# A change to a kernel

A Trainium2 kernel in Tile for eight cores. Each change is traced through the code before it is run; then its result is given, and at the end why.

## The inputs

From the reference program:

~~~python
kernel_name = 'mk_macaron_d2_jaxref_r8_b801ec'
~~~

The reference program's inputs, by name, type and shape, before any split over the cores:

~~~text
L0_attn_x: bfloat16 [1, 1024, 256]
L0_attn_Wq: bfloat16 [256, 256]
L0_attn_Wk: bfloat16 [64, 256]
L0_attn_Wv: bfloat16 [64, 256]
L0_attn_Wo: bfloat16 [256, 256]
L0_ffn_w_gate: bfloat16 [256, 8]
L0_ffn_w1: bfloat16 [8, 256, 512]
L0_ffn_w3: bfloat16 [8, 256, 512]
L0_ffn_w2: bfloat16 [8, 512, 256]
L1_attn_in_proj_w: bfloat16 [10272, 256]
L1_attn_conv_w: bfloat16 [6144, 1, 4]
L1_attn_conv_b: bfloat16 [6144]
L1_attn_dt_bias: bfloat16 [32]
L1_attn_A_log: bfloat16 [32]
L1_attn_D: bfloat16 [32]
L1_attn_norm_w: bfloat16 [4096]
L1_attn_out_proj_w: bfloat16 [256, 4096]
L1_ffn_w_gate: bfloat16 [256, 1024]
L1_ffn_w_up: bfloat16 [256, 1024]
L1_ffn_w_down: bfloat16 [1024, 256]
~~~

## The kernel

This version passes the check below.

~~~python
import numpy as np
import ml_dtypes
import concourse.bass as bass
from concourse import mybir
F32 = mybir.dt.float32
BF = mybir.dt.bfloat16
I32 = mybir.dt.int32
AF = mybir.ActivationFunctionType
OP = mybir.AluOpType
AX = mybir.AxisListType
ET = mybir.EngineType
GROUPS = [list(range(8))]
def input_shard_spec():
    return {}
def _tables():
    half = 4
    inv = 1.0 / (10000.0 ** (np.arange(half, dtype=np.float32) / np.float32(half)))
    ang = np.arange(1024, dtype=np.float32)[:, None] * inv[None, :].astype(np.float32)
    c, s = np.cos(ang), np.sin(ang)
    cs = np.concatenate([c, c, -s, s], axis=1).astype(np.float32)
    cs = np.concatenate([cs, cs * np.float32(8.0 ** -0.5)], axis=1)
    cs = cs.reshape(2, 8, 64, 32).transpose(1, 0, 2, 3).reshape(8, 128, 32)
    return np.ascontiguousarray(cs)
def kernel(tc, ins, outs):
    nc = tc.nc
    V, S, PE, GP, SY = nc.vector, nc.scalar, nc.tensor, nc.gpsimd, nc.sync
    out = outs[0]
    pid = nc.sync.partition_id()
    cs_d = nc.inline_tensor(_tables(), name="rope_tab")
    tri_np = np.triu(np.ones((128, 128), np.float32))
    id_d = nc.inline_tensor(np.eye(128, dtype=np.float32), name="ident_tab")
    tri_d = nc.inline_tensor(tri_np, name="tri_tab")
    low8 = np.broadcast_to(np.tril(np.ones((8, 8), np.float32), -1).reshape(1, 64), (128, 64))
    low8_d = nc.inline_tensor(np.ascontiguousarray(low8), name="low8_tab")
    hm = np.zeros((8, 128, 8), np.float32)
    for r in range(8):
        hm[r, :, (r // 4) * 4:(r // 4) * 4 + 4] = 1.0 / 512.0
    hm_d = nc.inline_tensor(hm, name="half_tab")
    from contextlib import ExitStack
    es = ExitStack()
    cp = es.enter_context(tc.tile_pool(name="const", bufs=1))
    wp = es.enter_context(tc.tile_pool(name="work", bufs=2))
    def T(shape, dt, name):
        return cp.tile(list(shape), dt, name=name)
    xs = T([128, 256], F32, "xs")
    xb = T([128, 256], BF, "xb")
    for hf in range(2):
        SY.dma_start(out=xb[hf * 64:hf * 64 + 64, :],
                     in_=ins["L0_attn_x"][0, bass.ds(pid * 64 + hf * 512, 64), :])
    identf = T([128, 128], F32, "identf")
    SY.dma_start(out=identf[:], in_=id_d[:, :])
    wgn = T([128, 2, 8], BF, "wgn")
    SY.dma_start(out=wgn[:], in_=ins["L0_ffn_w_gate"].rearrange("(k p) e -> p k e", p=128))
    low8t = T([128, 64], F32, "low8t")
    SY.dma_start(out=low8t[:], in_=low8_d[:, :])
    ms = ExitStack()
    mop = ms.enter_context(tc.tile_pool(name="moew", bufs=1))
    w1 = [mop.tile([128, 2, 512], BF, name=f"w1_{e}") for e in range(8)]
    w3 = [mop.tile([128, 2, 512], BF, name=f"w3_{e}") for e in range(8)]
    w2 = [mop.tile([128, 4, 256], BF, name=f"w2_{e}") for e in range(8)]
    def load_expert(e):
        SY.dma_start(out=w1[e][:], in_=ins["L0_ffn_w1"][e].rearrange("(k p) i -> p k i", p=128))
        SY.dma_start(out=w3[e][:], in_=ins["L0_ffn_w3"][e].rearrange("(k p) i -> p k i", p=128))
        SY.dma_start(out=w2[e][:], in_=ins["L0_ffn_w2"][e].rearrange("(m p) h -> p m h", p=128))
    for e in range(3):
        load_expert(e)
    wq_n = mop.tile([128, 2, 256], BF, name="wq_n")
    SY.dma_start(out=wq_n[:], in_=ins["L0_attn_Wq"].rearrange("(o p) e -> p o e", p=128))
    wkv_n = mop.tile([128, 256], BF, name="wkv_n")
    SY.dma_start(out=wkv_n[0:64, :], in_=ins["L0_attn_Wk"][:, :])
    SY.dma_start(out=wkv_n[64:128, :], in_=ins["L0_attn_Wv"][:, :])
    wo_n = mop.tile([128, 2, 256], BF, name="wo_n")
    SY.dma_start(out=wo_n[:], in_=ins["L0_attn_Wo"].rearrange("(o p) e -> p o e", p=128))
    cst = T([128, 32], F32, "cst")
    SY.dma_start(out=cst[:], in_=cs_d[bass.ds(pid, 1), :, :].rearrange("a p f -> (a p) f"))
    for e in range(3, 8):
        load_expert(e)
    fwg = T([128, 2, 1024], BF, "fwg")
    fwu = T([128, 2, 1024], BF, "fwu")
    fwd = T([128, 2, 4, 256], BF, "fwd")
    SY.dma_start(out=fwg[:], in_=ins["L1_ffn_w_gate"].rearrange("(k p) i -> p k i", p=128))
    SY.dma_start(out=fwu[:], in_=ins["L1_ffn_w_up"].rearrange("(k p) i -> p k i", p=128))
    SY.dma_start(out=fwd[:], in_=ins["L1_ffn_w_down"].rearrange("(b p j) h -> p b j h", b=2, j=4))
    tri = T([128, 128], F32, "tri")
    SY.dma_start(out=tri[:], in_=tri_d[:, :])
    ipw = ins["L1_attn_in_proj_w"]
    win_n = T([128, 10, 256], BF, "win_n")
    ipb = ipw[0:10240, :].rearrange("(m r p) e -> r p m e", r=8, p=128)
    SY.dma_start(out=win_n[:], in_=ipb[bass.ds(pid, 1)].rearrange("a p m e -> (a p) m e"))
    wdt_n = T([4, 256], BF, "wdt_n")
    dtb = ipw[10240:10272, :].rearrange("(i r) e -> r i e", r=8)
    SY.dma_start(out=wdt_n[:], in_=dtb[bass.ds(pid, 1)].rearrange("a i e -> (a i) e"))
    cw_n = T([128, 6, 4], BF, "cw_n")
    SY.dma_start(out=cw_n[:], in_=ins["L1_attn_conv_w"].rearrange("(m r p) o k -> r p m (o k)", r=8, p=128)
                 [bass.ds(pid, 1)].rearrange("a p m k -> (a p) m k"))
    cb_n = T([128, 6], BF, "cb_n")
    with nc.allow_non_contiguous_dma(reason="small"):
        SY.dma_start(out=cb_n[:], in_=ins["L1_attn_conv_b"].rearrange("(m r p) -> r p m", r=8, p=128)
                     [bass.ds(pid, 1)].rearrange("a p m -> (a p) m"))
        nw_n = T([128, 4], BF, "nw_n")
        SY.dma_start(out=nw_n[:], in_=ins["L1_attn_norm_w"].rearrange("(m r p) -> r p m", r=8, p=128)
                     [bass.ds(pid, 1)].rearrange("a p m -> (a p) m"))
        hv_n = T([128, 3, 4], BF, "hv_n")
        for n, key in enumerate(["L1_attn_dt_bias", "L1_attn_A_log", "L1_attn_D"]):
            SY.dma_start(out=hv_n[:, n, :], in_=ins[key].rearrange("(i r) -> r i", r=8)
                         [bass.ds(pid, 1)].to_broadcast([128, 4]))
    wou_n = T([128, 2, 4, 128], BF, "wou_n")
    opb = ins["L1_attn_out_proj_w"].rearrange("(o q) (i r p) -> r q o i p", q=128, r=8, p=128)
    for o in range(2):
        SY.dma_start(out=wou_n[:, o, :, :], in_=opb[bass.ds(pid, 1), :, o].rearrange("a q i p -> (a q) i p"))
    hmt = T([128, 8], F32, "hmt")
    SY.dma_start(out=hmt[:], in_=hm_d[bass.ds(pid, 1), :, :].rearrange("a p f -> (a p) f"))
    V.tensor_copy(out=xs[:], in_=xb[:])
    identb = T([128, 128], BF, "identb")
    V.tensor_copy(out=identb[:], in_=identf[:])
    wgf = T([128, 2, 8], F32, "wgf")
    V.tensor_copy(out=wgf[:], in_=wgn[:])
    nhalf = T([128, 1], F32, "nhalf")
    GP.memset(nhalf[:], -0.5)
    def layernorm(x, tag):
        st = wp.tile([128, 6], F32, name=f"st_{tag}", tag="st")
        mv = wp.tile([128, 2], F32, name=f"mv_{tag}", tag="mv")
        ve = wp.tile([128, 1], F32, name=f"ve_{tag}", tag="ve")
        r = wp.tile([128, 1], F32, name=f"rs_{tag}", tag="rstd")
        V.bn_stats(out=st[:], in_=x)
        V.bn_aggr(out=mv[:], in_=st[:])
        V.tensor_scalar(out=ve[:], in0=mv[:, 1:2], scalar1=1e-5, scalar2=None, op0=OP.add)
        GP.tensor_tensor(out=r[:], in0=ve[:], in1=nhalf[:], op=OP.pow)
        xn = wp.tile([128, 256], F32, name=f"xn_{tag}", tag="xn")
        V.tensor_scalar(out=xn[:], in0=x, scalar1=mv[:, 0:1], scalar2=r[:], op0=OP.subtract, op1=OP.mult)
        return xn
    def ln_T(x, psp, tag, want_f32=False, want_lo=False):
        xn = layernorm(x, tag)
        tp = psp.tile([128, 2, 128], F32, name=f"lnT_{tag}", tag="misc")
        for k in range(2):
            PE.transpose(tp[:, k, :], xn[:, k * 128:(k + 1) * 128], identf[:])
        xT = wp.tile([128, 2, 128], BF, name=f"xT_{tag}", tag="xT")
        V.tensor_copy(out=xT[:], in_=tp[:])
        if want_lo:
            xTl = wp.tile([128, 2, 128], BF, name=f"xTl_{tag}", tag="xTl")
            V.tensor_tensor(out=xTl[:], in0=tp[:], in1=xT[:], op=OP.subtract)
            return xT, xTl
        if not want_f32:
            return xT, None
        xTf = wp.tile([128, 2, 128], F32, name=f"xTf_{tag}", tag="xTf")
        S.copy(out=xTf[:], in_=tp[:])
        return xT, xTf
    wqkvT = mop.tile([128, 2, 384], BF, name="wqkvT")
    woT = mop.tile([128, 2, 256], BF, name="woT")
    def prep_att(psw):
        for k in range(2):
            t = psw.tile([128, 3, 128], BF, name=f"wqk{k}", tag="misc")
            for o in range(2):
                PE.transpose(t[:, o, :], wq_n[:, o, k * 128:(k + 1) * 128], identb[:])
            PE.transpose(t[:, 2, :], wkv_n[:, k * 128:(k + 1) * 128], identb[:])
            V.tensor_copy(out=wqkvT[:, k, :], in_=t[:].rearrange("p a b -> p (a b)"))
        t = psw.tile([128, 2, 2, 128], BF, name="wot", tag="misc")
        for k in range(2):
            for o in range(2):
                PE.transpose(t[:, k, o, :], wo_n[:, o, k * 128:(k + 1) * 128], identb[:])
        V.tensor_copy(out=woT[:], in_=t[:].rearrange("p k a b -> p k (a b)"))
    def moe(x_in, tag, extra=None):
        x_out = T([128, 256], F32, f"xmoe_{tag}")
        with tc.psum_pool(name=f"ps_moe{tag}", bufs=2, reuse_waits="tile") as psp:
            xT, xTf = ln_T(x_in, psp, f"moe{tag}", True)
            lg = psp.tile([128, 8], F32, name=f"lg{tag}", tag="misc")
            for k in range(2):
                PE.matmul(lg[:], lhsT=xTf[:, k, :], rhs=wgf[:, k, :], start=k == 0, stop=k == 1)
            th = wp.tile([128, 8], F32, name=f"th{tag}", tag="r8a")
            S.activation(out=th[:], in_=lg[:], func=AF.Tanh, scale=1.0 / 30.0)
            nm = wp.tile([128, 1], F32, name=f"nm{tag}", tag="r1a")
            V.tensor_reduce(out=nm[:], in_=th[:], axis=AX.X, op=OP.max)
            V.tensor_scalar(out=nm[:], in0=nm[:], scalar1=-15.0, scalar2=None, op0=OP.mult)
            ex = wp.tile([128, 8], F32, name=f"ex{tag}", tag="r8b")
            sm = wp.tile([128, 1], F32, name=f"sm{tag}", tag="r1b")
            tt = wp.tile([128, 8], F32, name=f"tt{tag}", tag="r8e")
            S.activation(out=tt[:], in_=th[:], func=AF.Tanh, scale=15.0, bias=nm[:])
            dn = wp.tile([128, 8], F32, name=f"dn{tag}", tag="r8f")
            V.tensor_scalar(out=dn[:], in0=tt[:], scalar1=-1.0, scalar2=1.0, op0=OP.mult, op1=OP.add)
            V.reciprocal(out=dn[:], in_=dn[:])
            V.scalar_tensor_tensor(out=ex[:], in0=tt[:], scalar=1.0, in1=dn[:], op0=OP.add, op1=OP.mult)
            V.tensor_reduce(out=sm[:], in_=ex[:], axis=AX.X, op=OP.add)
            gt = wp.tile([128, 8, 8], F32, name=f"gt{tag}", tag="r64a")
            eq = wp.tile([128, 8, 8], F32, name=f"eq{tag}", tag="r64b")
            ej = th[:].unsqueeze(1).to_broadcast([128, 8, 8])
            ei = th[:].unsqueeze(2).to_broadcast([128, 8, 8])
            V.tensor_tensor(out=gt[:], in0=ej, in1=ei, op=OP.is_gt)
            V.tensor_tensor(out=eq[:], in0=ej, in1=ei, op=OP.is_equal)
            V.tensor_tensor(out=eq[:], in0=eq[:], in1=low8t[:].rearrange("p (a b) -> p a b", a=8), op=OP.mult)
            V.tensor_tensor(out=gt[:], in0=gt[:], in1=eq[:], op=OP.add)
            rk = wp.tile([128, 8], F32, name=f"rk{tag}", tag="r8c")
            V.tensor_reduce(out=rk[:], in_=gt[:], axis=AX.X, op=OP.add)
            ri = wp.tile([128, 1], F32, name=f"ri{tag}", tag="r1c")
            V.reciprocal(out=ri[:], in_=sm[:])
            V.tensor_scalar(out=rk[:], in0=rk[:], scalar1=1.5, scalar2=0.5, op0=OP.is_lt, op1=OP.mult)
            wt = wp.tile([128, 8], F32, name=f"wt{tag}", tag="r8d")
            V.scalar_tensor_tensor(out=wt[:], in0=ex[:], scalar=ri[:], in1=rk[:], op0=OP.mult, op1=OP.mult)
            for e in range(8):
                h1 = psp.tile([128, 4, 128], F32, name=f"h1_{tag}{e}", tag="h1")
                h3 = psp.tile([128, 4, 128], F32, name=f"h3_{tag}{e}", tag="h3")
                for (h, w) in ((h1, w1[e]), (h3, w3[e])):
                    for m in range(4):
                        for k in range(2):
                            PE.matmul(h[:, m, :], lhsT=w[:, k, m * 128:(m + 1) * 128], rhs=xT[:, k, :],
                                      start=k == 0, stop=k == 1)
                sg = wp.tile([128, 4, 128], F32, name=f"sg{tag}{e}", tag="sg")
                S.activation(out=sg[:], in_=h1[:], func=AF.Silu)
                hT = wp.tile([128, 4, 128], BF, name=f"hT{tag}{e}", tag="hT")
                V.tensor_tensor(out=hT[:], in0=sg[:], in1=h3[:], op=OP.mult)
                if extra is not None and e == 5:
                    extra(psp)
                o = psp.tile([128, 256], F32, name=f"o{tag}{e}", tag="o")
                for m in range(4):
                    PE.matmul(o[:], lhsT=hT[:, m, :], rhs=w2[e][:, m, :], start=m == 0, stop=m == 3)
                V.scalar_tensor_tensor(out=x_out[:], in0=o[:], scalar=wt[:, e:e + 1],
                                       in1=x_in if e == 0 else x_out[:], op0=OP.mult, op1=OP.add)
        return x_out
    winT = T([128, 2, 10, 128], BF, "winT")
    wdtT = T([128, 2, 4], BF, "wdtT")
    woutT = T([128, 4, 256], BF, "woutT")
    dg = T([128, 6, 4, 128], BF, "dg")
    dD = T([128, 4, 128], BF, "dD")
    hvf = T([128, 3, 4], F32, "hvf")
    cwf = T([128, 6, 4], F32, "cwf")
    cbf = T([128, 6], F32, "cbf")
    nwf = T([128, 4], F32, "nwf")
    trib = T([128, 128], BF, "trib")
    tris = T([128, 128], BF, "tris")
    nA = T([128, 4], F32, "nA")
    def prep_mamba_pool():
        GP.tensor_copy(out=hvf[:], in_=hv_n[:])
        GP.tensor_copy(out=cwf[:], in_=cw_n[:])
        GP.tensor_copy(out=cbf[:], in_=cb_n[:])
        GP.tensor_copy(out=nwf[:], in_=nw_n[:])
        GP.tensor_copy(out=trib[:], in_=tri[:])
        GP.tensor_tensor(out=tris[:], in0=ones32[:], in1=tri[:], op=OP.subtract)
        for m in range(6):
            for k in range(4):
                GP.tensor_scalar(out=dg[:, m, k, :], in0=identb[:], scalar1=cwf[:, m, k:k + 1], scalar2=1.0,
                                 op0=OP.mult, op1=OP.mult)
        for i in range(4):
            GP.tensor_scalar(out=dD[:, i, :], in0=identb[:], scalar1=hvf[:, 2, i:i + 1], scalar2=1.0,
                             op0=OP.mult, op1=OP.mult)
    def prep_mamba(psw):
        for m0 in range(0, 10, 2):
            t = psw.tile([128, 2, 2, 128], BF, name=f"wint{m0}", tag="misc")
            for k in range(2):
                for m in range(2):
                    PE.transpose(t[:, k, m, :], win_n[:, m0 + m, k * 128:(k + 1) * 128], identb[:])
            S.copy(out=winT[:, :, m0:m0 + 2, :], in_=t[:])
        t = psw.tile([128, 2, 4], BF, name="wdtt", tag="misc")
        for k in range(2):
            PE.transpose(t[:, k, :], wdt_n[:, k * 128:(k + 1) * 128], identb[0:4, 0:4])
        S.copy(out=wdtT[:], in_=t[:])
        for i in range(4):
            t = psw.tile([128, 2, 128], BF, name=f"wout{i}", tag="misc")
            for o in range(2):
                PE.transpose(t[:, o, :], wou_n[:, o, i, :], identb[:])
            S.activation(out=woutT[:, i, :], in_=t[:].rearrange("p a b -> p (a b)"), func=AF.Copy,
                         scale=nwf[:, i:i + 1])
    def ffn(x_in, tag, extra=None):
        x_out = T([128, 256], F32, f"xffn_{tag}")
        with tc.psum_pool(name=f"ps_ffn{tag}", bufs=2, reuse_waits="tile") as psp:
            xT, _ = ln_T(x_in, psp, f"ffn{tag}")
            o = psp.tile([128, 256], F32, name=f"fo{tag}", tag="o")
            hs_l = []
            for b in range(2):
                g = psp.tile([128, 4, 128], F32, name=f"fg{tag}{b}", tag="h1")
                u = psp.tile([128, 4, 128], F32, name=f"fu{tag}{b}", tag="h3")
                for (h, w) in ((g, fwg), (u, fwu)):
                    for j in range(4):
                        for k in range(2):
                            PE.matmul(h[:, j, :], lhsT=w[:, k, bass.DynSlice(b * 512 + j, 128, 4)],
                                      rhs=xT[:, k, :], start=k == 0, stop=k == 1)
                sg = wp.tile([128, 4, 128], F32, name=f"fsg{tag}{b}", tag="sg")
                S.activation(out=sg[:], in_=g[:], func=AF.Silu)
                h = wp.tile([128, 4, 128], F32, name=f"fh{tag}{b}", tag="fh")
                V.tensor_tensor(out=h[:], in0=sg[:], in1=u[:], op=OP.mult)
                a = wp.tile([128, 4, 128], F32, name=f"fa{tag}{b}", tag="fa")
                S.activation(out=a[:], in_=h[:], func=AF.Abs)
                av = a[:].rearrange("p (q t) f -> p q t f", t=2)
                mx = wp.tile([128, 2, 128], F32, name=f"fmx{tag}{b}", tag="fmx")
                mn = wp.tile([128, 2, 128], F32, name=f"fmn{tag}{b}", tag="fmn")
                G = wp.tile([128, 2, 2, 128], BF, name=f"fG{tag}{b}", tag="fG")
                V.tensor_tensor(out=mx[:], in0=av[:, :, 0, :], in1=av[:, :, 1, :], op=OP.max)
                V.tensor_tensor(out=mn[:], in0=av[:, :, 0, :], in1=av[:, :, 1, :], op=OP.min)
                V.tensor_tensor(out=G[:, :, 0, :], in0=av[:, :, 0, :], in1=av[:, :, 1, :], op=OP.is_ge)
                V.tensor_scalar(out=G[:, :, 1, :], in0=G[:, :, 0, :], scalar1=-1.0, scalar2=1.0, op0=OP.mult, op1=OP.add)
                CD = wp.tile([128, 3, 128], BF, name=f"fCD{tag}{b}", tag="fCD")
                V.tensor_tensor(out=CD[:, 0, :], in0=mn[:, 0, :], in1=mx[:, 1, :], op=OP.is_ge)
                V.tensor_tensor(out=CD[:, 1, :], in0=mn[:, 1, :], in1=mx[:, 0, :], op=OP.is_gt)
                V.tensor_copy(out=CD[:, 2, :], in_=CD[:, 0, :])
                for q in range(2):
                    V.tensor_tensor(out=G[:, q], in0=G[:, q],
                                    in1=CD[:, q + 1, :].unsqueeze(1).to_broadcast([128, 2, 128]), op=OP.subtract)
                    V.tensor_tensor(out=G[:, q], in0=G[:, q],
                                    in1=CD[:, q, :].unsqueeze(1).to_broadcast([128, 2, 128]), op=OP.max)
                hs = wp.tile([128, 4, 128], BF, name=f"fhs{tag}{b}", tag="fhs")
                V.tensor_tensor(out=hs[:], in0=h[:], in1=G[:].rearrange("p q t f -> p (q t) f"), op=OP.mult)
                hs_l.append(hs)
            if extra is not None:
                extra(psp)
            for b in range(2):
                for j in range(4):
                    PE.matmul(o[:], lhsT=hs_l[b][:, j, :], rhs=fwd[:, b, j, :], start=b == 0 and j == 0,
                              stop=b == 1 and j == 3)
            V.scalar_tensor_tensor(out=x_out[:], in0=o[:], scalar=0.5, in1=x_in, op0=OP.mult, op1=OP.add)
        return x_out
    x1 = moe(xs[:], "a", prep_att)
    x2 = T([128, 256], F32, "x2")
    kvm = mop.tile([128, 384], BF, name="kvm")
    kva = mop.tile([128, 8, 384], BF, name="kva")
    kp = mop.tile([128, 8, 32], BF, name="kp")
    qp = mop.tile([128, 2, 4, 4, 32], BF, name="qp")
    GP.memset(kp[:], 0.0)
    GP.memset(kp[:, :, 24:25], 1.0)
    GP.memset(qp[:], 0.0)
    GP.memset(kvm[:, 256:384], 1.0)
    onesb = T([128, 128], BF, "onesb")
    GP.memset(onesb[:], 1.0)
    zerob = T([128, 128], BF, "zerob")
    GP.memset(zerob[:], 0.0)
    ones32 = T([128, 128], F32, "ones32")
    GP.memset(ones32[:], 1.0)
    qT = mop.tile([128, 2, 4, 128], BF, name="qT")
    with tc.psum_pool(name="ps_qkv", bufs=1, reuse_waits="tile") as psp:
        xT, xTl = ln_T(x1[:], psp, "att", want_lo=True)
        qkv = psp.tile([128, 384], F32, name="qkv")
        for i, xx in enumerate((xT, xTl)):
            for k in range(2):
                PE.matmul(qkv[:], lhsT=xx[:, k, :], rhs=wqkvT[:, k, :], start=i + k == 0, stop=i + k == 2)
        rr = mop.tile([128, 40, 8], F32, name="rr")
        r2 = mop.tile([128, 40, 8], F32, name="r2")
        qk3 = qkv[:, 0:320].rearrange("p (h d) -> p h d", d=8)
        def rope(lo, hi, o):
            n = hi - lo
            V.tensor_tensor(out=rr[:, lo:hi, :], in0=qk3[:, lo:hi, :],
                            in1=cst[:, o:o + 8].unsqueeze(1).to_broadcast([128, n, 8]), op=OP.mult)
            V.tensor_tensor(out=r2[:, lo:hi, 0:4], in0=qk3[:, lo:hi, 4:8],
                            in1=cst[:, o + 8:o + 12].unsqueeze(1).to_broadcast([128, n, 4]), op=OP.mult)
            V.tensor_tensor(out=r2[:, lo:hi, 4:8], in0=qk3[:, lo:hi, 0:4],
                            in1=cst[:, o + 12:o + 16].unsqueeze(1).to_broadcast([128, n, 4]), op=OP.mult)
            V.tensor_tensor(out=rr[:, lo:hi, :], in0=rr[:, lo:hi, :], in1=r2[:, lo:hi, :], op=OP.add)
        rope(32, 40, 0)
        kr = rr[:, 32:40, :]
        V.tensor_copy(out=kp[:, :, 0:8], in_=kr)
        S.copy(out=kp[:, :, 8:16], in_=kr)
        V.tensor_tensor(out=kp[:, :, 16:24], in0=kr, in1=kp[:, :, 0:8], op=OP.subtract)
        ktp = psp.tile([128, 2, 128], BF, name="ktp")
        for s in range(2):
            PE.transpose(ktp[:, s, :], kp[:, s * 4:(s + 1) * 4, :].rearrange("p j d -> p (j d)"), identb[:])
        S.copy(out=kvm[:, 256:384].rearrange("p (h d) -> p h d", d=16)[:, :, 0:8],
               in_=qkv[:, 320:384].rearrange("p (h d) -> p h d", d=8))
        V.tensor_copy(out=kvm[:, 0:256], in_=ktp[:].rearrange("p a b -> p (a b)"))
        with tc.collective(replica_groups=GROUPS, shared_outs=[kva[:]], sems=1, stream="kv") as cc:
            (recv,) = cc.sems
            inc = cc.remote_dma_broadcast_einops(kva[:], kvm[:], remote_sem=recv, repeat="R p f -> S p R f")
            cc.wait_inc(recv, inc, acquire=[kva[:]])
        sq = mop.tile([128, 40, 8], F32, name="sq")
        nrm = T([128, 40], F32, "nrm")
        cq = T([128, 32], F32, "cq")
        S.activation(out=sq[:, 32:40, :], in_=kr, func=AF.Square)
        V.tensor_reduce(out=nrm[:, 32:40], in_=sq[:, 32:40, :], axis=AX.X, op=OP.add)
        kms = psp.tile([128, 8], F32, name="kms")
        PE.matmul(kms[:], lhsT=ones32[:], rhs=nrm[:, 32:40], start=True, stop=True)
        for s in range(2):
            hs = slice(s * 16, (s + 1) * 16)
            rope(s * 16, (s + 1) * 16, 16)
            qr = rr[:, hs, :].rearrange("p (j g) d -> p g j d", g=4)
            S.activation(out=sq[:, hs, :], in_=rr[:, hs, :], func=AF.Square)
            V.tensor_copy(out=qp[:, s, :, :, 0:8], in_=qr)
            S.copy(out=qp[:, s, :, :, 16:24], in_=qr)
            V.tensor_reduce(out=nrm[:, hs], in_=sq[:, hs, :], axis=AX.X, op=OP.add)
            V.tensor_tensor(out=cq[:, hs].rearrange("p (h g) -> p h g", g=4),
                            in0=nrm[:, hs].rearrange("p (h g) -> p h g", g=4),
                            in1=kms[:, s * 4:s * 4 + 4].unsqueeze(2).to_broadcast([128, 4, 4]), op=OP.mult)
            S.activation(out=cq[:, hs], in_=cq[:, hs], func=AF.Sqrt, scale=2.56 / 128.0)
            if s == 1:
                tc.keep_in_program_order(S.preload_act_table_set("exp_and_others"))
            V.tensor_tensor(out=qp[:, s, :, :, 8:16], in0=qr, in1=qp[:, s, :, :, 0:8], op=OP.subtract)
            V.tensor_scalar(out=cq[:, hs], in0=cq[:, hs], scalar1=-1.0, scalar2=40.0, op0=OP.mult, op1=OP.add)
            V.tensor_scalar(out=qp[:, s, :, :, 24], in0=cq[:, hs].rearrange("p (j g) -> p g j", g=4),
                            scalar1=0.0, scalar2=None, op0=OP.min)
            qtp = psp.tile([128, 4, 128], BF, name=f"qtp{s}")
            for g in range(4):
                PE.transpose(qtp[:, g, :], qp[:, s, g].rearrange("p j d -> p (j d)"), identb[:])
            V.tensor_copy(out=qT[:, s], in_=qtp[:])
    ctok = mop.tile([128, 256], BF, name="ctok")
    cT = mop.tile([128, 2, 128], BF, name="cT")
    def attend(psp, pp, tag, check=None):
        pairs = [(s, R, jj) for s in range(2) for R in range(8) for jj in range(2)]
        oc, exs = {}, {}
        def emit_sc(n):
            s, R, jj = pairs[n]
            sc = psp.tile([128, 2, 512], F32, name=f"sc{tag}{n}", tag="sc", bufs=3)
            for j2 in range(2):
                j = jj * 2 + j2
                PE.matmul(sc[:, j2, :], lhsT=kva[32 * j:32 * j + 32, R, s * 128:(s + 1) * 128],
                          rhs=qT[32 * j:32 * j + 32, s].rearrange("p g q -> p (g q)"), start=True, stop=True)
            exs[n] = pp.tile([128, 2, 512], BF, name=f"ex{tag}{n}", tag="ex")
            S.activation(out=exs[n][:], in_=sc[:], func=AF.Exp)
        def emit_pv(n):
            s, R, jj = pairs[n]
            if R == 0 and jj == 0:
                oc[s] = psp.tile([128, 512], F32, name=f"oc{tag}{s}", tag="oc", bufs=2)
                PE.matmul(oc[s][:], lhsT=zerob[:], rhs=qT[:, s].rearrange("p g q -> p (g q)"), start=True,
                          stop=False, skip_group_check=True)
            for j2 in range(2):
                j = jj * 2 + j2
                kv = s * 4 + j
                PE.matmul(oc[s][32 * j:32 * j + 16, :], lhsT=kva[:, R, 256 + kv * 16:256 + kv * 16 + 16],
                          rhs=exs[n][:, j2, :], start=False, stop=R == 7, tile_position=(0, 32 * j),
                          skip_group_check=True)
        tz = {}
        def norm_a(s):
            ocs = wp.tile([128, 4, 128], F32, name=f"ocs{tag}{s}", tag="ocs")
            ov = oc[s][:].rearrange("p (g q) -> p g q", g=4)
            if s == 0:
                V.tensor_copy(out=ocs[:], in_=ov)
            else:
                V.tensor_copy(out=ocs[:, 0:2], in_=ov[:, 0:2])
                S.copy(out=ocs[:, 2:4], in_=ov[:, 2:4])
            tz[s] = psp.tile([128, 4, 4, 32], F32, name=f"tz{tag}{s}", tag="oc", bufs=2)
            return ocs
        def norm_b(s, ocs):
            for g in range(4):
                PE.transpose(tz[s][:, g].rearrange("p j d -> p (j d)"), ocs[:, g, :], identf[:])
            rz = wp.tile([128, 4, 4], F32, name=f"rz{tag}{s}", tag="rz")
            V.reciprocal(out=rz[:], in_=tz[s][:, :, :, 8])
            V.tensor_tensor(out=ctok[:, s * 128:(s + 1) * 128].rearrange("p (j g d) -> p g j d", j=4, g=4),
                            in0=tz[s][:, :, :, 0:8], in1=rz[:].unsqueeze(3).to_broadcast([128, 4, 4, 8]), op=OP.mult)
            if check is not None:
                zg = wp.tile([128, 4, 4], F32, name=f"zg{tag}{s}", tag="zg")
                V.tensor_scalar(out=zg[:], in0=tz[s][:, :, :, 8], scalar1=1e-30, scalar2=None, op0=OP.is_ge)
                V.scalar_tensor_tensor(out=check[:, s].rearrange("p (a b) -> p a b", a=4), in0=tz[s][:, :, :, 8],
                                       scalar=1e36, in1=zg[:], op0=OP.is_le, op1=OP.mult)
        emit_sc(0)
        emit_sc(1)
        for u in range(1, 16):
            emit_sc(2 * u)
            emit_sc(2 * u + 1)
            emit_pv(2 * u - 2)
            emit_pv(2 * u - 1)
            if u == 8:
                ocs0 = norm_a(0)
            if u == 11:
                norm_b(0, ocs0)
        emit_pv(30)
        emit_pv(31)
        ocs1 = norm_a(1)
        norm_b(1, ocs1)
        ct = psp.tile([128, 2, 128], BF, name=f"ct{tag}", tag="sc", bufs=3)
        ao = psp.tile([128, 256], F32, name=f"ao{tag}", tag="sc", bufs=3)
        if check is not None:
            cnt = psp.tile([1, 32], F32, name=f"cnt{tag}", tag="sc", bufs=3)
        for s in range(2):
            PE.transpose(ct[:, s, :], ctok[:, s * 128:(s + 1) * 128], identb[:])
        if check is not None:
            PE.matmul(cnt[:], lhsT=onesb[:, 0:1], rhs=check[:].rearrange("p s f -> p (s f)"), start=True, stop=True)
            V.tensor_copy(out=cT[:], in_=ct[:])
            V.tensor_reduce(out=flag[:], in_=cnt[:], axis=AX.X, op=OP.min)
        else:
            V.tensor_copy(out=cT[:], in_=ct[:])
        for s in range(2):
            PE.matmul(ao[:], lhsT=cT[:, s, :], rhs=woT[:, s, :], start=s == 0, stop=s == 1)
        V.tensor_tensor(out=x2[:], in0=ao[:], in1=x1[:], op=OP.add)
    goodz = T([128, 2, 16], BF, "goodz")
    flag = T([1, 1], I32, "flag")
    with tc.psum_pool(name="ps_att", bufs=1, reuse_waits="tile") as psp, \
            tc.tile_pool(name="pexp", bufs=6) as pp, \
            tc.manual_schedule(engines={ET.PE, ET.Activation}):
        attend(psp, pp, "", goodz)
        prep_mamba_pool()
        S.activation(out=nA[:], in_=hvf[:, 1, :], func=AF.Exp)
        S.preload_act_table_set("silu_and_others")
    good = nc.values_load(flag[0:1, 0:1], min_val=0, max_val=128)
    with tc.If(good < 128):
        rmax = T([128, 2, 4, 4], F32, "rmax")
        with tc.psum_pool(name="ps_max", bufs=1) as psp:
            for s in range(2):
                for g in range(4):
                    for j in range(4):
                        rows = slice(32 * j, 32 * j + 32)
                        mx = psp.tile([128, 2, 512], F32, name=f"mx{s}{g}{j}", tag="mx", bufs=2)
                        for R0 in range(2):
                            PE.matmul(mx[:, R0, :], lhsT=qT[rows, s, g, :],
                                      rhs=kva[rows, R0 * 4:R0 * 4 + 4, s * 128:(s + 1) * 128], start=True, stop=True)
                        V.tensor_reduce(out=rmax[:, s, g, j:j + 1], in_=mx[:].rearrange("p a b -> p (a b)"),
                                        axis=AX.X, op=OP.max)
            for s in range(2):
                V.tensor_tensor(out=qp[:, s, :, :, 24], in0=qp[:, s, :, :, 24], in1=rmax[:, s], op=OP.subtract)
                qtp = psp.tile([128, 4, 128], BF, name=f"qtm{s}", tag="qtm", bufs=2)
                for g in range(4):
                    PE.transpose(qtp[:, g, :], qp[:, s, g].rearrange("p j d -> p (j d)"), identb[:])
                V.tensor_copy(out=qT[:, s], in_=qtp[:])
        with tc.psum_pool(name="ps_att2", bufs=1) as psp, tc.tile_pool(name="pexp2", bufs=4) as pp:
            attend(psp, pp, "m")
            S.preload_act_table_set("silu_and_others")
    V.tensor_scalar(out=nA[:], in0=nA[:], scalar1=-1.0, scalar2=None, op0=OP.mult)
    x3 = moe(x2[:], "b")
    ms.close()
    mam = es.enter_context(tc.tile_pool(name="mam", bufs=1, reuse_waits="tile"))
    x4 = ffn(x3[:], "a", prep_mamba)
    x5 = T([128, 256], F32, "x5")
    xTa = mam.tile([128, 8, 2, 2, 64], BF, name="xTa")
    pre = mam.tile([128, 6, 1027], BF, name="pre")
    xc = mam.tile([128, 6, 1024], BF, name="xc")
    gt = mam.tile([128, 4, 1024], BF, name="gt")
    GP.memset(pre[:, :, 0:3], 0.0)
    with tc.psum_pool(name="ps_ln5", bufs=1, reuse_waits="tile") as psp:
        xT, _ = ln_T(x4[:], psp, "mam")
        with tc.collective(replica_groups=GROUPS, shared_outs=[xTa[:]], sems=1, stream="xt") as cc:
            (recv,) = cc.sems
            inc = cc.remote_dma_broadcast_einops(
                xTa[:].rearrange("p R k h j -> p R (k h j)"), xT[:].rearrange("p k f -> p (k f)"),
                remote_sem=recv, repeat="R p f -> S p R f")
            cc.wait_inc(recv, inc, acquire=[xTa[:]])
    dtf = T([128, 8, 4], F32, "dtf")
    af = T([128, 8, 4], F32, "af")
    ab = T([128, 8, 4], BF, "ab")
    dec = T([128, 8, 4], F32, "dec")
    etot = T([128, 8, 4], F32, "etot")
    epst = T([128, 1], F32, "epst")
    GP.memset(epst[:], 1e-6)
    state = [T([128, 4, 128], BF, f"state{i}") for i in range(2)]
    ta = mam.tile([128, 8, 4, 128], BF, name="ta")
    yb = ta
    Eall = mam.tile([128, 8, 2, 4, 128], BF, name="Eall")
    etI = mam.tile([128, 7, 4, 128], BF, name="etI")
    with tc.psum_pool(name="ps_mam", bufs=1, reuse_waits="tile") as psp, \
            tc.tile_pool(name="m2", bufs=3) as mp:
        def bank(name, tag, shape=(128, 4, 128), dt=F32, bufs=2):
            return psp.tile(list(shape), dt, name=name, tag=tag, bufs=bufs)
        def fill(n):
            warm = bank(f"warm{n}", "D", (128, 512))
            for _ in range(n):
                tc.keep_in_program_order(PE.matmul(warm[:], lhsT=identb[:], start=True, stop=True,
                                                   rhs=dg[:, 0].rearrange("p k f -> p (k f)")))
        fill(5)
        order = tc.manual_schedule(engines={ET.Activation})
        order.__enter__()
        tc.keep_in_program_order(S.preload_act_table_set("natural_log_exp_and_others"))
        dps = bank("dps", "X", (128, 8, 4), bufs=1)
        for c in range(8):
            hf, c4 = divmod(c, 4)
            for b in range(2):
                for k in range(2):
                    PE.matmul(dps[64 * b:64 * b + 64, c, :], lhsT=xTa[:, 2 * c4 + b, k, hf, :], rhs=wdtT[:, k, :],
                              start=k == 0, stop=k == 1, tile_position=(0, 64 * b))
        V.tensor_tensor(out=dtf[:], in0=dps[:], in1=hvf[:, 0, :].unsqueeze(1).to_broadcast([128, 8, 4]), op=OP.add)
        tx = T([128, 8, 4], F32, "tx")
        dtr = dtf[:].rearrange("p c h -> p (c h)")
        V.scalar_tensor_tensor(out=tx[:].rearrange("p c h -> p (c h)"), in0=dtr,
                               scalar=-1.0, in1=dtr, op0=OP.mult, op1=OP.min)
        S.activation(out=tx[:], in_=tx[:], func=AF.Exp)
        S.activation(out=tx[:], in_=tx[:], func=AF.Ln, bias=1.0)
        V.scalar_tensor_tensor(out=dtr, in0=dtr, scalar=0.0, in1=tx[:].rearrange("p c h -> p (c h)"),
                               op0=OP.max, op1=OP.add)
        V.tensor_tensor(out=af[:], in0=dtf[:], in1=nA[:].unsqueeze(1).to_broadcast([128, 8, 4]), op=OP.mult)
        V.tensor_copy(out=ab[:], in_=af[:])
        cum = bank("cum", "B", (128, 2, 32), bufs=1)
        PE.matmul(cum[:, 0, :], lhsT=tri[:], rhs=af[:].rearrange("p c h -> p (c h)"), start=True, stop=True)
        PE.matmul(cum[:, 1, :], lhsT=ones32[:], rhs=af[:].rearrange("p c h -> p (c h)"), start=True, stop=True)
        cums = T([128, 2, 32], F32, "cums")
        V.tensor_copy(out=cums[:], in_=cum[:])
        V.tensor_tensor(out=cums[:, 0, :], in0=cums[:, 1, :], in1=cums[:, 0, :], op=OP.subtract)
        for c in range(8):
            for h in range(4):
                eng = V if c in (0, 1, 4) else GP
                eng.tensor_scalar(out=ta[:, c, h, :], in0=tris[:], scalar1=af[:, c, h:h + 1], scalar2=1.0,
                                  op0=OP.mult, op1=OP.mult)
        def decay_vectors():
            S.activation(out=dec[:].rearrange("p c h -> p (c h)"), in_=cums[:, 0, :], func=AF.Exp)
            S.activation(out=etot[:].rearrange("p c h -> p (c h)"), in_=cums[:, 1, :], func=AF.Exp)
            V.tensor_tensor(out=dec[:], in0=dec[:], in1=dtf[:], op=OP.mult)
        def decays(c):
            for n in range(2):
                dd = bank(f"dd{c}_{n}", "D")
                for h in range(4):
                    PE.matmul(dd[:, h, :], lhsT=ta[:, c, h, :] if n == 0 else
                              ab[:, c, h:h + 1].to_broadcast([128, 128]), rhs=trib[:], start=True, stop=True)
                S.activation(out=Eall[:, c, n], in_=dd[:], func=AF.Exp)
        def proj(hf, m):
            pj = bank(f"pj{hf}{m}", "P", (128, 512))
            for k in range(2):
                PE.matmul(pj[:], lhsT=winT[:, k, m, :], rhs=xTa[:, :, k, hf, :], start=k == 0, stop=k == 1)
            if m < 4:
                S.activation(out=gt[:, m, hf * 512:(hf + 1) * 512], in_=pj[:], func=AF.Silu)
            else:
                V.tensor_copy(out=pre[:, m - 4, 3 + hf * 512:3 + (hf + 1) * 512], in_=pj[:])
        def conv(hf, m):
            mm = m - 4
            if m == 7 or (hf, m) == (0, 6):
                cs = mp.tile([128, 512], F32, name=f"cs{hf}{m}", tag="cs", bufs=2)
                V.tensor_scalar(out=cs[:], in0=pre[:, mm, hf * 512:hf * 512 + 512], scalar1=cwf[:, mm, 0:1],
                                scalar2=cbf[:, mm:mm + 1], op0=OP.mult, op1=OP.add)
                for k in range(1, 4):
                    V.scalar_tensor_tensor(out=cs[:], in0=pre[:, mm, hf * 512 + k:hf * 512 + k + 512],
                                           scalar=cwf[:, mm, k:k + 1], in1=cs[:], op0=OP.mult, op1=OP.add)
                S.activation(out=xc[:, mm, hf * 512:(hf + 1) * 512], in_=cs[:], func=AF.Silu)
                return
            spare = {(0, 4): "X", (0, 5): "B"}.get((hf, m))
            cv = bank(f"cv{hf}{m}", spare or "C", (128, 512), bufs=1 if spare else 2)
            for k in range(4):
                PE.matmul(cv[:], lhsT=dg[:, mm, k, :], rhs=pre[:, mm, hf * 512 + k:hf * 512 + k + 512],
                          start=k == 0, stop=k == 3)
            S.activation(out=xc[:, mm, hf * 512:(hf + 1) * 512], in_=cv[:], func=AF.Silu, bias=cbf[:, mm:mm + 1])
        ss = [T([128, 16], F32, f"ss{hf}") for hf in range(2)]
        Ms, xdts, cprs, xtoks, xsts, Ys = {}, {}, {}, {}, {}, {}
        def state_rows(c):
            ts = slice(c * 128, (c + 1) * 128)
            cpr = cprs[c] = mp.tile([128, 4, 128], BF, name=f"cpr{c}", tag="cpr", bufs=7)
            GP.tensor_tensor(out=cpr[:], in0=Eall[:, c, 1],
                             in1=xc[:, 5, ts].unsqueeze(1).to_broadcast([128, 4, 128]), op=OP.mult)
        def chunk_a(c):
            ts = slice(c * 128, (c + 1) * 128)
            xtp = bank(f"xtp{c}", "X", (128, 5, 128), BF, 1)
            for h in range(5):
                PE.transpose(xtp[:, h, :], xc[:, h, ts], identb[:])
            cbp = bank(f"cbp{c}", "B", (128, 128), bufs=1)
            PE.matmul(cbp[:], lhsT=xc[:, 4, ts], rhs=xc[:, 5, ts], start=True, stop=True)
            xtok = xtoks[c] = mp.tile([128, 5, 128], BF, name=f"xtok{c}", tag="xtok")
            (V.tensor_copy if c < 4 else S.copy)(out=xtok[:], in_=xtp[:])
            cbm = mp.tile([128, 128], BF, name=f"cbm{c}", tag="cbm")
            V.tensor_tensor(out=cbm[:], in0=cbp[:], in1=tri[:], op=OP.mult)
            if 0 < c < 4:
                state_rows(c)
            M = Ms[c] = mp.tile([128, 4, 128], BF, name=f"M{c}", tag="M")
            V.tensor_tensor(out=M[:], in0=Eall[:, c, 0], in1=cbm[:].unsqueeze(1).to_broadcast([128, 4, 128]),
                            op=OP.mult)
            if c < 7:
                xst = xsts[c] = mp.tile([128, 4, 128], BF, name=f"xst{c}", tag="xst")
                GP.tensor_tensor(out=xst[:], in0=xtok[:, 0:4, :],
                                 in1=dec[:, c, :].unsqueeze(2).to_broadcast([128, 4, 128]), op=OP.mult)
            xdt = xdts[c] = mp.tile([128, 4, 128], BF, name=f"xdt{c}", tag="xdt")
            for h in range(4):
                V.tensor_scalar(out=xdt[:, h, :], in0=xtok[:, h, :], scalar1=dtf[:, c, h:h + 1], scalar2=None,
                                op0=OP.mult)
        def chunk_b(c):
            chunk_r(c)
            chunk_y(c)
            chunk_g(c)
            chunk_s(c)
        def chunk_r(c):
            if c < 7:
                stp = bank(f"stp{c}", "D")
                PE.matmul(stp[:].rearrange("p h d -> p (h d)"), lhsT=xtoks[c][:, 4, :],
                          rhs=xsts[c][:].rearrange("p h d -> p (h d)"), start=True, stop=c == 0,
                          skip_group_check=True)
                if c > 0:
                    for h in range(4):
                        PE.matmul(stp[:, h, :], lhsT=etI[:, c, h, :], rhs=state[c % 2][:, h, :], start=False,
                                  stop=True, skip_group_check=True)
                S.copy(out=state[(c + 1) % 2][:], in_=stp[:])
        def chunk_y(c):
            ts = slice(c * 128, (c + 1) * 128)
            Y = bank(f"Y{c}", "D")
            for h in range(4):
                PE.matmul(Y[:, h, :], lhsT=xdts[c][:, h, :], rhs=Ms[c][:, h, :], start=True, stop=False)
                PE.matmul(Y[:, h, :], lhsT=dD[:, h, :], rhs=xc[:, h, ts], start=False, stop=c == 0)
                if c > 0:
                    PE.matmul(Y[:, h, :], lhsT=state[c % 2][:, h, :], rhs=cprs[c][:, h, :], start=False, stop=True)
            Ys[c] = Y
        def chunk_g(c):
            ts = slice(c * 128, (c + 1) * 128)
            V.tensor_tensor(out=yb[:, c], in0=Ys[c][:], in1=gt[:, :, ts], op=OP.mult)
        def chunk_s(c):
            hf, c4 = divmod(c, 4)
            ysq = mp.tile([128, 4, 128], BF, name=f"ysq{c}", tag="ysq")
            if c < 4:
                V.tensor_tensor(out=ysq[:], in0=yb[:, c], in1=yb[:, c], op=OP.mult)
            else:
                S.activation(out=ysq[:], in_=yb[:, c], func=AF.Square)
            ssp = bank(f"ssp{c}", "B", (128, 4), bufs=1)
            for h in range(4):
                PE.matmul(ssp[:, h:h + 1], lhsT=ysq[:, h, :], rhs=onesb[:, 0:1], start=True, stop=True)
            V.tensor_copy(out=ss[hf][:, c4 * 4:c4 * 4 + 4], in_=ssp[:])
        ssa = [T([128, 8, 16], F32, f"ssa{hf}") for hf in range(2)]
        def sums(hf):
            with tc.collective(replica_groups=GROUPS, shared_outs=[ssa[hf][:]], sems=1, stream=f"ss{hf}") as cc:
                (recv,) = cc.sems
                inc = cc.remote_dma_broadcast_einops(ssa[hf][:], ss[hf][:], remote_sem=recv, repeat="R p f -> S p R f")
                cc.wait_inc(recv, inc, acquire=[ssa[hf][:]])
        rsb = {}
        def rstd(hf):
            sm = T([128, 16, 8], F32, f"ssm{hf}")
            V.tensor_tensor(out=sm[:], in0=ssa[hf][:].rearrange("p r f -> p f r"),
                            in1=hmt[:].unsqueeze(1).to_broadcast([128, 16, 8]), op=OP.mult)
            vr = T([128, 16], F32, f"vr{hf}")
            V.tensor_reduce(out=vr[:], in_=sm[:], axis=AX.X, op=OP.add)
            S.activation(out=vr[:], in_=vr[:], func=AF.Sqrt, bias=epst[:])
            rsf = T([128, 16], F32, f"rsf{hf}")
            V.reciprocal(out=rsf[:], in_=vr[:])
            rsb[hf] = T([128, 16], BF, f"rsb{hf}")
            V.tensor_copy(out=rsb[hf][:], in_=rsf[:])
        ops, pos = {}, {}
        def outp(hf, c4):
            c = hf * 4 + c4
            ys = yb[:, c]
            rp = bank(f"rp{c}", "P")
            for h in range(4):
                PE.matmul(rp[:, h, :], lhsT=rsb[hf][:, c4 * 4 + h:c4 * 4 + h + 1].to_broadcast([128, 128]),
                          rhs=identb[:], start=True, stop=True)
            if hf == 0 or c4 % 2:
                rps = mp.tile([128, 4, 128], BF, name=f"rps{c}", tag="rps")
                S.copy(out=rps[:], in_=rp[:])
                (GP if hf == 0 else V).tensor_tensor(out=ys, in0=ys, in1=rps[:], op=OP.mult)
            else:
                V.tensor_tensor(out=ys, in0=ys, in1=rp[:], op=OP.mult)
        def outm(hf, c4):
            c = hf * 4 + c4
            if c4 == 0:
                ops[hf] = [bank(f"op{hf}{eh}", "C", (128, 512)) for eh in range(2)]
            for eh in range(2):
                for h in range(4):
                    PE.matmul(ops[hf][eh][:, c4 * 128:(c4 + 1) * 128], lhsT=woutT[:, h, eh * 128:(eh + 1) * 128],
                              rhs=yb[:, c, h, :], start=h == 0, stop=h == 3)
        def exchange(hf):
            po = mp.tile([128, 8, 2, 64], BF, name=f"po{hf}", tag="po")
            pr = mp.tile([128, 8, 2, 64], BF, name=f"pr{hf}", tag="pr")
            for eh in range(2):
                (S.copy if eh == 0 or hf == 0 else V.tensor_copy)(
                    out=po[:, :, eh, :], in_=ops[hf][eh][:].rearrange("p (s j) -> p s j", s=8))
            with tc.collective(replica_groups=GROUPS, shared_outs=[pr[:]], sems=1, stream=f"a2a{hf}") as cc:
                (recv,) = cc.sems
                inc = cc.remote_dma_broadcast_einops(
                    pr[:].rearrange("p r k j -> p r (k j)"), po[:].rearrange("p s k j -> p s (k j)"),
                    remote_sem=recv, rearrange="R p S f -> S p R f")
                cc.wait_inc(recv, inc, acquire=[pr[:]])
            pos[hf] = pr
        def resid(hf):
            pr = pos[hf]
            xo = bank(f"xo{hf}", "P", (128, 256))
            ps = slice(hf * 64, hf * 64 + 64)
            for k in range(2):
                for R in range(8):
                    PE.matmul(xo[ps, k * 128:(k + 1) * 128], lhsT=pr[:, R, k, :], rhs=identb[:],
                              start=R == 0, stop=R == 7, tile_position=(0, hf * 64))
            V.tensor_tensor(out=x5[ps, :], in0=xo[ps, :], in1=x4[ps, :], op=OP.add)
        def carry(c, eng):
            for h in range(4):
                eng.tensor_scalar(out=etI[:, c, h, :], in0=identb[:], scalar1=etot[:, c, h:h + 1], scalar2=1.0,
                                  op0=OP.mult, op1=OP.mult)
        proj(0, 8)
        proj(0, 9)
        todo = [(0, 6), (0, 4), (0, 7), (0, 5), (1, 8), (1, 9), (1, 6), (1, 7)]
        for c in range(8):
            decays(c)
            proj(*todo[c])
            if c == 1:
                decay_vectors()
        for m in (8, 9, 4, 5, 6, 7):
            conv(0, m)
        proj(1, 4)
        proj(1, 5)
        for c in range(1, 7):
            carry(c, V if c < 4 else GP)
        chunk_a(0)
        for m in range(4):
            proj(0, m)
        order.__exit__(None, None, None)
        chunk_a(1)
        chunk_b(0)
        conv(1, 6)
        conv(1, 8)
        conv(1, 9)
        chunk_a(2)
        chunk_b(1)
        conv(1, 7)
        conv(1, 4)
        conv(1, 5)
        chunk_a(3)
        chunk_b(2)
        for m in range(4):
            proj(1, m)
        chunk_a(4)
        order = tc.manual_schedule(engines={ET.PE, ET.Activation, ET.DVE, ET.Pool})
        order.__enter__()
        state_rows(4)
        for c in range(3, 8):
            if c < 6:
                chunk_a(c + 2)
                state_rows(c + 2)
            chunk_r(c)
            chunk_y(c)
            if c > 3:
                chunk_s(c - 1)
            if c == 4:
                sums(0)
            chunk_g(c)
            if c == 5:
                rstd(0)
            if c == 6:
                outp(0, 0)
                outp(0, 1)
        chunk_s(7)
        sums(1)
        outp(0, 2)
        outp(0, 3)
        outm(0, 0)
        fill(2)
        rstd(1)
        outm(0, 1)
        outp(1, 0)
        outp(1, 1)
        outm(0, 2)
        outm(0, 3)
        exchange(0)
        outm(1, 0)
        outp(1, 2)
        outm(1, 1)
        outp(1, 3)
        outm(1, 2)
        outm(1, 3)
        exchange(1)
        S.preload_act_table_set("silu_and_others")
        resid(0)
        resid(1)
        order.__exit__(None, None, None)
    x6 = ffn(x5[:], "b")
    xob = T([128, 256], BF, "xob")
    V.tensor_copy(out=xob[:], in_=x6[:])
    fin = T([128, 8, 256], BF, "fin")
    with tc.collective(replica_groups=GROUPS, shared_outs=[fin[:]], sems=1, stream="fin") as cc:
        (recv,) = cc.sems
        inc = cc.remote_dma_broadcast_einops(fin[:], xob[:], remote_sem=recv, repeat="R p f -> S p R f")
        cc.wait_inc(recv, inc, acquire=[fin[:]])
    ov = out[0].rearrange("(hf r j) e -> hf j r e", hf=2, r=8)
    for hf in range(2):
        SY.dma_start(out=ov[hf], in_=fin[hf * 64:hf * 64 + 64, :, :])
    es.close()
~~~

## The check

Each version is built for the chip and then run in the instruction-level simulator with its race detector on. The run must end, and the outputs must be finite and agree with the reference within bounds. A version can fail by a data race, a semaphore race, a deadlock, NaN or inf, wrong values, a read of memory that it has not written, or a refusal by the build. The simulator fills memory that was never written with NaN and refuses most reads of bytes that still belong to an earlier tile. Tile gives a tile its slot at its first write; tiles of one tag take their slots in the order in which the code first writes them, while other ready work may be reordered; a deadlock over slots is found when the kernel is built.

## Change 1, to the kernel above

~~~diff
--- before.py
+++ after.py
@@ -380,7 +380,7 @@
             V.tensor_tensor(out=qp[:, s, :, :, 8:16], in0=qr, in1=qp[:, s, :, :, 0:8], op=OP.subtract)
             V.tensor_scalar(out=cq[:, hs], in0=cq[:, hs], scalar1=-1.0, scalar2=40.0, op0=OP.mult, op1=OP.add)
             V.tensor_scalar(out=qp[:, s, :, :, 24], in0=cq[:, hs].rearrange("p (j g) -> p g j", g=4),
-                            scalar1=0.0, scalar2=None, op0=OP.min)
+                            scalar1=0.0, scalar2=0.0, op0=OP.min, op1=OP.mult)
             qtp = psp.tile([128, 4, 128], BF, name=f"qtp{s}")
             for g in range(4):
                 PE.transpose(qtp[:, g, :], qp[:, s, g].rearrange("p j d -> p (j d)"), identb[:])
~~~

### Trace

1. There is one hunk, in the `qp[:, s, :, :, 24]` write. The instruction was `min(cq, 0)`. It is now `min(cq, 0) * 0`, with `scalar2=0.0` and `op1=OP.mult`. It touches `cq` (fp32, SBUF, 16 columns per `s`) and column 24 of `qp` (bf16). No bank, semaphore, tag, shape or index changes.

2. Is the operand form legal? `cq[:, hs]` rearranged to `p g j` is [128, 4, 4], and so is the output. Both immediates are fp32, and VectorE both reads and writes SBUF. The kernel already uses a two-op `tensor_scalar` with immediates one line earlier. The engine, instruction count and dependencies are the same, so no ordering changes.

3. Who reads column 24? `PE.transpose(qtp[:, g, :], ...)` carries it into `qT`, row 32*j+24. In `kp`, `GP.memset(kp[:, :, 24:25], 1.0)` makes the partner 1. Each score is therefore q·k plus column 24. Rows 25 to 31 are zero on both sides. The column is a per-query shift, constant over all keys.

4. What value did it hold? The `Sqrt` call gives sqrt(2.56/128 * |q|² * sum|k|²), which is 1.6·B with B = |q|·rms|k|. Then `cq = 40 - 1.6B`, and the minimum with 0 leaves 0 whenever B <= 25. Above that it is negative: B = 50 gave -40. The new value is 0 or -0 in every case. A finite `cq` cannot give NaN here. `nrm` is a sum of squares of finite values, so the root is real.

5. Does the shift alter the attention result? Numerator and denominator both scale by exp(shift). `kvm[:, 256:384]` holds V in columns 0 to 7 of each 16 and 1.0 in column 8, so `tz[..., 8]` is the sum of exps and `tz[..., 0:8]` is divided by it. The shift cancels exactly in theory. For s=0 and s=1, and R from 0 to 7, every block uses the same query column, so the cancellation covers all 1024 keys. Only range remains in question.

6. Can exp overflow without the shift? fp32 and bf16 reach about 3e38, so scores under about 88 stay finite. With q and k of order one in an 8-wide head and the 8^-0.5 factor in `_tables`, scores would be a few units and the old value was already 0. The printed input lines do not give the weight scale. The hi/lo split of `kp` and `qp` hints that scores can be larger than that, so the range is not closed by the code alone.

7. What happens with larger scores? `check` is 1 only when the sum is >= 1e-30 and <= 1e36. `onesb` sums it over 128 partitions, `flag` takes the minimum, and `tc.If(good < 128)` enters the fallback. An infinite sum makes `is_le` false, and a NaN fails the comparison too, so the count falls below 128.

8. Does the fallback still work with column 24 at zero? `mx` multiplies the old `qT` by `kva`, giving score + 0. The first trip s=0, g=0, j=0 writes `rmax[:, 0, 0, 0:1]`; the last writes `rmax[:, 1, 3, 3:4]`. Then column 24 becomes 0 - rmax. The row maximum sits near zero after bf16 rounding; a rounding error of one or two at |700| only scales both parts. `attend(psp, pp, "m")` rewrites `ctok`, `cT` and `x2` in full. The old pairing, cq - max(score+cq), gives the same net shift of -max(score). No collective lies inside the `If`, so cores may take different branches.

9. What remains on that path? The first `attend` would have produced inf in `exs`, and NaN where V of mixed sign meets inf, before being overwritten. A simulator objecting to non-finite values on the way would stop there. This needs scores past about 88, which moderate weights would not give.

10. Underflow: without a negative shift the sum is larger than before, so small sums become less likely. Rows with all strongly negative scores had the same shift or a lower one earlier.

11. Weighing: no race, space or build change is introduced. The riskiest access is the `AF.Exp` over unshifted `sc`. Softmax cancellation closes its value, and the `good < 128` branch backs its range. The leading forecast is a pass, with non-finite intermediates as the main alternative.

Verdict before the run: it passes the check (chance of passing: 70 in 100).

### Result

The version produced NaN or inf.

~~~text
concourse.bass_interp.WorkerFailure: Worker process crashed during simulation: 1 (exit code 1), 2 (exit code 1), 3 (exit code 1), 4 (exit code 1)
Worker 1 raised bass_rust.NonfiniteError: dt.float32@sc0_631_set:[[1024, 128], [1, 1024]]_acted has 86 nonfinite elements, 0.06561279296875%
(The other workers' errors are in this exception's `raised`, and on stderr.)
~~~

## Trying a fix

Step 9 found it: with `scalar2=0.0`, `AF.Exp` overflows on Worker 1's `sc0` tile, 86 of 128 x 1024 elements; workers 2 to 4's texts are absent. The repair caps unshifted scores before `AF.Exp`, with the guard's bound below exp(cap), so capped rows take the fallback.

~~~diff
--- before.py
+++ after.py
@@ -399,4 +399,6 @@
                           rhs=qT[32 * j:32 * j + 32, s].rearrange("p g q -> p (g q)"), start=True, stop=True)
             exs[n] = pp.tile([128, 2, 512], BF, name=f"ex{tag}{n}", tag="ex")
+            if check is not None:
+                V.tensor_scalar(out=sc[:], in0=sc[:], scalar1=70.0, scalar2=None, op0=OP.min)
             S.activation(out=exs[n][:], in_=sc[:], func=AF.Exp)
         def emit_pv(n):
@@ -434,5 +436,5 @@
                 V.tensor_scalar(out=zg[:], in0=tz[s][:, :, :, 8], scalar1=1e-30, scalar2=None, op0=OP.is_ge)
                 V.scalar_tensor_tensor(out=check[:, s].rearrange("p (a b) -> p a b", a=4), in0=tz[s][:, :, :, 8],
-                                       scalar=1e36, in1=zg[:], op0=OP.is_le, op1=OP.mult)
+                                       scalar=1e30, in1=zg[:], op0=OP.is_le, op1=OP.mult)
         emit_sc(0)
         emit_sc(1)
~~~

exp(70) is about 2.5e30; 1024 such terms stay near 2.6e33, so sums remain finite. One capped key exceeds 1e30, so `flag` drops below 128 and the fallback recomputes everything with the row maximum. The VectorE cap works in place, adding no space, and follows the same dependency order. The main risk is the fallback branch, possibly never run in the passing version, whose values or build behaviour may hide another fault. Chance of passing: 77 in 100.

The patched version passed the check.

The pass bears the cause out: column 24 stays zero and the capped exp is finite. Worker 1's overflowing scores are capped, so by the code its `flag` falls below 128 and its fallback ran with accepted values; the patched version was not run on a chip. The patch makes that exp finite and so only quiets the check: without it the printed guard would send the same core to the fallback. It gives up the direct path for sums between 1e30 and 1e36, and in the first `attend` it puts a VectorE step between the score matmuls of each tile and their exp. The new bound was not tested alone.

## Why change 1 failed

The deciding rule comes from the check's list and its message: an activation result must be finite where it is computed, whatever replaces it later. Before the change, min(40 - 1.6B, 0) in column 24 lowered the large scores before the exp.

On a chip the printed guard would discard the overflowed result, so only the checker objects.

The trace in hindsight. Step 9 met the cause and dismissed it: scores past about 88 are ones "which moderate weights would not give". Nothing printed supports that. The code pointed the other way: a shift that starts only at B above 25, the `good < 128` guard and a whole max-subtracting fallback all allow for large scores. Step 6 left the range open, and step 11 then wrote that the `good < 128` branch "backs its range", although step 9 had noted that the first exp runs before the branch.

Step 6 also said "the old value was already 0", on the assumption of q and k of order one. The result refutes that assumption for the overflowing queries: the kernel before the change passed with the same unshifted scores, so their old shift was below 0. The cancellation and guard logic in steps 5 and 7 hold, and the patched version relies on both.

To carry over. When a change removes a shift ahead of an exp, bound the raw scores before trusting cancellation or a later guard: the check rejects inf at the exp, even where a fallback would replace the result.
